# A change to a kernel

A Trainium2 kernel in Tile. Each change is traced through the code before it is run; then its result is given, and at the end why.

## The inputs

From the reference program:

~~~python
kernel_name = 'mk_xattn_ffn_d2_seqx_r4_e822e7'
~~~

The reference program's inputs, by name, type and shape:

~~~text
x: float32 [16, 512, 256]
ctx_1024: float32 [16, 64, 256]
mask_SxS2_bk0: bool [512, 64]
mask_BxS2_bk1: bool [16, 64]
L0_xattn_Wq: float32 [256, 256]
L0_xattn_bq: float32 [256]
L0_xattn_Wk: float32 [256, 256]
L0_xattn_bk: float32 [256]
L0_xattn_Wv: float32 [256, 256]
L0_xattn_bv: float32 [256]
L0_xattn_Wo: float32 [256, 256]
L0_xattn_bo: float32 [256]
L0_ffn_Wr: float32 [256, 8]
L0_ffn_br: float32 [8]
L0_ffn_W_up: float32 [4, 256, 682]
L0_ffn_b_up: float32 [4, 682]
L0_ffn_W_down: float32 [8, 682, 256]
L0_ffn_b_down: float32 [8, 256]
L1_xattn_wq: float32 [256, 256]
L1_xattn_bq: float32 [256]
L1_xattn_wk: float32 [256, 256]
L1_xattn_bk: float32 [256]
L1_xattn_wv: float32 [256, 256]
L1_xattn_bv: float32 [256]
L1_xattn_wo: float32 [256, 256]
L1_xattn_bo: float32 [256]
L1_ffn_Wg: float32 [8, 256, 256]
L1_ffn_Wu: float32 [8, 256, 256]
L1_ffn_Wd: float32 [8, 256, 256]
L1_ffn_Wr: float32 [256, 8]
L1_ffn_temperature: float32 [1]
~~~

## The kernel

This version passes the check below. Parts that the changes do not touch are left out, as marked.

~~~python
import math
from contextlib import ExitStack
import numpy as np
import concourse.bass as bass
import concourse.tile as tile
from concourse import mybir
from concourse.masks import make_identity
from concourse._compat import with_exitstack
F32 = mybir.dt.float32
F32R = mybir.dt.float32r
F16 = mybir.dt.float16
BF16 = mybir.dt.bfloat16
# ... lines 13 to 17 left out
PSUM = bass.MemoryType.PSUM
DRAM = bass.MemoryType.DRAM
P = 128
B, S, D = 16, 512, 256
SK = 64
H, HD = 16, 16
NP = H // 2
VW = 2 * HD + 2
NT = B * S
NJ = S // P
NC = D // P
NE = 8
CAP = NT // NE
# ... lines 31 to 34 left out
FLAST = FCH[-1][1]
ROW = D + NE
I1 = 256
EPS = 1e-5
NEG = -100000000.0
BIG = 1e30
# ... lines 41 to 46 stand in the diff
def bc(ap, axis, shape):
    return ap.unsqueeze(axis).to_broadcast(shape)
@with_exitstack
def xattn_moe_kernel(ctx: ExitStack, tc: tile.TileContext, a: dict, out: bass.AP):
    nc = tc.nc
    const = ctx.enter_context(tc.tile_pool(name="const", bufs=1))
    dram = ctx.enter_context(tc.tile_pool(name="dram", bufs=1, space=DRAM))
    x1_d = dram.tile([NT, D], F32, name="x1_d")
    h1_d = dram.tile([NT, ROW], F32, name="h1_d")
    w1_d = dram.tile([NE, P, 3 * 2 * NC * I1], F32, name="w1_d")
    k_d = [dram.tile([2, B, D, 2 * SK], F32, name=f"k_d{n}") for n in range(2)]
    q_d = [dram.tile([B, 2, D, S], F32, name=f"q_d{n}") for n in range(2)]
    nm_d = [dram.tile([B, 32, S], F32, name=f"nm_d{n}") for n in range(2)]
    ident = const.tile([P, P], F32, name="ident")
    make_identity(nc, ident)
    esh = const.tile([P, 1], F32, name="esh")
    nc.gpsimd.memset(esh, ESH)
    neg = const.tile([P, 1], F32, name="neg")
    nc.gpsimd.memset(neg, NEG)
    ones2 = const.tile([32, 2, SK], F32, name="ones2")
    nc.gpsimd.memset(ones2, 1.0)
    nc.gpsimd.affine_select(
        out=ones2, in_=ones2, pattern=[[-2, 2], [0, SK]], compare_op=ALU.is_ge,
        fill=0.0, base=0, channel_multiplier=1,
    )
    nc.gpsimd.affine_select(
        out=ones2, in_=ones2, pattern=[[2, 2], [0, SK]], compare_op=ALU.is_ge,
# ... lines 74 to 80 left out
    nc.vector.tensor_scalar(odd[:, 0:1], odd[:, 0:1], -1.0, 1.0, ALU.mult, ALU.add)
    users = {}
    def take(t, b):
        assert users.get(id(t)) is None, "still in use"
        users[id(t)] = b
    def leave(t):
        users[id(t)] = None
    def keyed(n, pool, nk, nv):
        lay[n]["kst"], lay[n]["vbd"] = [], []
        for i in range(nk):
            k = pool.tile([P, NP, 2 * SK], F32R, name=f"kst{i}")
            nc.vector.memset(k.bitcast(F32), 0.0)
            nc.vector.tensor_copy(
                k[KR:P], bc(ones2.rearrange("r i k -> r (i k)"), 1, [32, NP, 2 * SK])
            )
            lay[n]["kst"].append(k)
        for i in range(nv):
            v = pool.tile([P, NP, 3, VW], BF16, name=f"vbd{i}")
            nc.vector.memset(v, 0.0)
            nc.vector.memset(v[0:64, :, 0, HD : HD + 1], 1.0)
            nc.vector.memset(v[64:128, :, 0, VW - 1 : VW], 1.0)
            lay[n]["vbd"].append(v)
    lay = {}
    def layer(n, pool):
        w = {}
        for k in "qo":
            for s in "hl":
                w[k + s] = pool.tile([P, NC, D], F32R, name=f"w{k}{s}{n}")
        w["v3"] = pool.tile([P, B // 2, 3, D], BF16, name=f"v3{n}")
        w["bq"] = pool.tile([P, NC], F32, name=f"bq{n}")
        w["bo"] = pool.tile([P, D], F32, name=f"bo{n}")
        lay[n] = w
    def products(ps, pairs):
        last = len(pairs) - 1
        for i, ((lh, ll), (rh, rl)) in enumerate(pairs):
# ... lines 116 to 121 stand in the diff
        ve = wk.tile([P, NJ], F32, tag="ln_ve", name="ln_ve")
        rs = wk.tile([P, NJ], F32, tag="ln_rs", name="ln_rs")
        t = wk.tile([P, NJ], F32, tag="ln_t", name="ln_t")
        for j in range(NJ):
            nc.vector.bn_stats(st[:, j, :], x[:, j, :])
        for j in range(NJ):
            nc.vector.bn_aggr(mv[:, j, :], st[:, j, :])
        v = nc.vector
        v.tensor_scalar(ve, mv[:, :, 1], EPS, None, ALU.add)
        v.tensor_scalar(
            rs.bitcast(I32), ve.bitcast(I32), -0.5, float(0x5F3759DF), ALU.mult, ALU.add
        )
        for _ in range(3):
            v.scalar_tensor_tensor(t, rs, -0.5, rs, ALU.mult, ALU.mult)
            v.tensor_tensor(t, t, ve, ALU.mult)
            v.scalar_tensor_tensor(rs, t, 1.5, rs, ALU.add, ALU.mult)
        if act:
            v.scalar_tensor_tensor(t, mv[:, :, 0], -1.0, rs, ALU.mult, ALU.mult)
# ... lines 140 to 142 left out
                )
        else:
            for j in range(NJ):
                nc.vector.tensor_scalar(
                    h[:, j, :], x[:, j, :], mv[:, j, 0:1], rs[:, j : j + 1], ALU.subtract, ALU.mult
                )
# ... lines 149 to 170 stand in the diff
                for c in range(NC)
            ])
# ... lines 173 to 209 stand in the diff
                    nc.tensor.matmul(
                        sc[:, bass.ts(k, P)], lhsT=T[:KR, p, bass.ts(j, P)], rhs=kst[:KR, p, :],
                        start=True, stop=True,
                    )
# ... lines 214 to 229 stand in the diff
                ps[:32, bass.ts(j, P)], nm[:, j].rearrange("p i s q -> p (i s q)").bitcast(F32), ident
            )
        nmT = wk.tile([32, S], F32, tag="nmT", name="nmT")
        nc.scalar.copy(nmT, ps[:32, :])
        nc.sync.dma_start(out=nm_d[n][b], in_=nmT)
# ... lines 235 to 245 stand in the diff
            if n == 1:
                nc.vector.scalar_tensor_tensor(e, ps, 0.0, penT, ALU.min, ALU.add)
                nc.scalar.activation(e, e, AF.Exp, bias=esh)
            else:
# ... lines 250 to 312 stand in the diff
                    ((oT[0][:, 2 * k + c, :], oT[1][:, 2 * k + c, :]), (w["oh"][:, c, :], w["ol"][:, c, :]))
                    for c in range(NC)
# ... lines 315 to 323 stand in the diff
        nc.sync.dma_start(out=w["bq"], in_=a[f"bq{n}"])
        nc.vector.tensor_scalar(w["bq"], w["bq"], 0.25, None, ALU.mult)
        bk = sp.tile([P, NC], F32, name=f"bk{n}")
        nc.sync.dma_start(out=bk, in_=a[f"bk{n}"])
        bv = sp.tile([P, D], F32, name=f"bv{n}")
        nc.sync.dma_start(out=bv, in_=a[f"bv{n}"].partition_broadcast(P))
        cx = sp.tile([P, NC, B * SK], F32, tag="big", name="cx")
        nc.sync.dma_start(out=cx, in_=a["ctxT"].rearrange("(c p) k -> p c k", p=P))
        cT = [sp.tile([P, NC, B * SK], F32R, tag=f"cT{s}", name=f"cT{s}") for s in "hl"]
        def load(k, hi, lo, scale=1.0):
            t = sp.tile([P, NC, D], F32, tag="wst", name="wst", bufs=2)
            nc.sync.dma_start(out=t, in_=a[f"W{k}{n}"].rearrange("(c p) m -> p c m", p=P))
            nc.scalar.activation(hi, t, AF.Copy, scale=scale)
            nc.vector.scalar_tensor_tensor(lo, t, scale, hi, ALU.mult, ALU.subtract)
        wk_ = [sp.tile([P, NC, D], F32R, tag=f"wk{s}", name=f"wk{s}") for s in "hl"]
        wv_ = [sp.tile([P, NC, D], F32R, tag=f"wv{s}", name=f"wv{s}") for s in "hl"]
        load("k", *wk_)
        for c in range(NC):
            nc.scalar.copy(cT[0][:, c, :], cx[:, c, :])
            nc.vector.tensor_tensor(cT[1][:, c, :], cx[:, c, :], cT[0][:, c, :], ALU.subtract)
        load("q", w["qh"], w["ql"], 0.25)
        yield
        for m in range(NC):
            for half in range(2):
                cols = bass.ts(half, 512)
                ps = bank("k")
                products(ps, [
                    ((wk_[0][:, c, bass.ts(m, P)], wk_[1][:, c, bass.ts(m, P)]), (cT[0][:, c, cols], cT[1][:, c, cols]))
# ... lines 352 to 354 left out
                kf = sp.tile([P, 512], F32, tag="kf", name="kf", bufs=2)
                nc.scalar.activation(kf, ps, AF.Identity, bias=b1)
                kk = [sp.tile([P, 8, 2, SK], F32R, tag=f"kk{s}", name=f"kk{s}", bufs=2) for s in "hl"]
                for i in range(2):
                    o1 = odd[:, i : i + 1]
                    kv = kf.rearrange("p (b k) -> p b k", k=SK)
                    nc.scalar.activation(kk[0][:, :, i], kv, AF.Copy, scale=o1)
                    nc.vector.scalar_tensor_tensor(kk[1][:, :, i], kv, o1, kk[0][:, :, i], ALU.mult, ALU.subtract)
                for s in range(2):
                    nc.sync.dma_start(
                        out=k_d[n][s, bass.ts(half, 8), bass.ts(m, P)].rearrange("b p k -> p b k"),
                        in_=kk[s].rearrange("p b i k -> p b (i k)").bitcast(F32),
                    )
                yield
        load("v", *wv_)
        load("o", w["oh"], w["ol"])
        yield
        for t in range(B // 2):
            ps = bank("v")
            products(ps[:, :D], [
                ((cT[0][:, c, bass.ts(t, P)], cT[1][:, c, bass.ts(t, P)]), (wv_[0][:, c, :], wv_[1][:, c, :]))
                for c in range(NC)
            ])
            v = sp.tile([P, D], F32, tag="vv", name="vv", bufs=2)
            nc.vector.tensor_tensor(v, ps[:, :D], bv, ALU.add)
            nc.vector.tensor_copy(w["v3"][:, t, 0, :], v)
            nc.gpsimd.tensor_tensor(v, v, w["v3"][:, t, 0, :], ALU.subtract)
            nc.vector.tensor_copy(w["v3"][:, t, 1, :], v)
            nc.gpsimd.tensor_tensor(w["v3"][:, t, 2, :], v, w["v3"][:, t, 1, :], ALU.subtract)
            yield
    def copy_dve(o, i):
        nc.vector.tensor_copy(o, i)
    def copy_act(o, i):
        nc.scalar.copy(o, i)
    hp = ctx.enter_context(tc.tile_pool(name="hp", bufs=1))
    gates = hp.tile([P, NJ, NE, B], F32, name="gates")
    with tc.tile_pool(name="wa1", bufs=1) as w1, tc.tile_pool(name="pa", bufs=8, space=PSUM) as pa:
        stack = ctx.enter_context(ExitStack())
        def bank(name):
            return pa.tile([P, 512], F32, tag="bank", name=name)
        layer(0, w1)
        keyed(0, w1, 3, 2)
        with tc.tile_pool(name="setup0", bufs=1) as sp:
            for _ in prepare(0, sp, bank):
                pass
        wk = stack.enter_context(tc.tile_pool(name="wa", bufs=2))
        wr0 = w1.tile([P, NC, NE], F32, name="wr0")
        nc.sync.dma_start(out=wr0, in_=a["Wr0"].rearrange("(c p) e -> p c e", p=P))
# ... lines 403 to 426 stand in the diff
                    nc.tensor.matmul(
                        ps[:, bass.ts(j, NE)], lhsT=hT[:, c, bass.ts(j, P)], rhs=wr0[:, c, :],
                        start=(c == 0), stop=(c == NC - 1),
                    )
            z = wk.tile(sh, F32, tag="z", name="z")
            nc.vector.tensor_tensor(
                z, ps[:, : NJ * NE].rearrange("p (j e) -> p j e", e=NE), bc(br0, 1, sh), ALU.add
            )
            zs = wk.tile([P, NJ], F32, tag="zs", name="zs")
# ... lines 436 to 460 stand in the diff
            tc.tile_pool(name="pb", bufs=8, space=PSUM) as pb:
        def bank(name):
            return pb.tile([P, 512], F32, tag="bank", name=name)
        stackb = ctx.enter_context(ExitStack())
        grp = w1.tile([P, 8, 16], F32, name="grp")
# ... lines 466 to 474 left out
        bup = w1.tile([P, NE // 2, NF], F32, name="bup")
        nc.sync.dma_start(out=bup, in_=a["b_up"])
        def split_w(hi, lo, t):
            nc.scalar.copy(hi, t)
            nc.gpsimd.tensor_tensor(lo, t, hi, ALU.subtract)
        def load_up(g):
            w = [wp.tile([P, NC, F0], F32R, tag=f"wup{s}", name=f"wup{s}") for s in "hl"]
            for c in range(NC):
                t = wp.tile([P, F0], F32, tag="wst", name="wst")
                nc.sync.dma_start(out=t, in_=a["W_up"][g, bass.ts(c, P), :])
                split_w(w[0][:, c, :], w[1][:, c, :], t)
            return w
        def load_down(e):
            w = [wp.tile([P, NF, D], F32R, tag=f"wdn{s}", name=f"wdn{s}") for s in "hl"]
            full = (NF - 1) * FC
            t = wp.tile([P, NF, D], F32, tag="wst2", name="wst2", bufs=1)
# ... lines 491 to 501 left out
        posf = w1.tile([P, NJ, NE, B], F32, name="posf")
        with tc.tile_pool(name="tk", bufs=1) as tk, tc.tile_pool(name="setup1", bufs=1) as sp:
# ... lines 504 to 510 left out
            ps = bank("ps_g")
            for j in range(NJ):
                nc.tensor.transpose(ps[:, bass.ts(j, P)], gates[:, j].rearrange("p e b -> p (e b)"), ident)
            nc.vector.tensor_copy(v.rearrange("r p j -> r j p"), ps.rearrange("r (j p) -> r j p", j=NJ))
            v = v.rearrange("r p j -> r (p j)")
            def over_rows(m, x, name):
                t = bank(name)
                nc.tensor.matmul(t[:, 0:1], lhsT=m, rhs=x, start=True, stop=True)
                return t[:, 0:1]
            kv = prepare(1, sp, bank)
            thr = tk.tile([P, 1], I32, name="thr")
            nc.vector.memset(thr, 0)
            with tc.tile_pool(name="tk2", bufs=2) as t2:
                for bit in range(29, -1, -1):
                    cand = t2.tile([P, 1], I32, tag="cand", name="cand")
                    nc.vector.tensor_scalar(cand, thr, 1 << bit, None, ALU.bitwise_or)
                    ge = t2.tile([P, S], F32, tag="ge", name="ge")
                    cnt = t2.tile([P, 1], F32, tag="cnt", name="cnt")
                    nc.vector.tensor_scalar(
                        ge, v, cand.bitcast(F32), None, ALU.is_ge, ALU.add, accum_out=cnt
# ... lines 531 to 535 left out
                    if bit % 2 == 0:
                        next(kv, None)
            for _ in kv:
                pass
            thf = thr.bitcast(F32)
            gt = tk.tile([P, S], F32, name="gt")
            ngt = tk.tile([P, 1], F32, name="ngt")
            nc.vector.tensor_scalar(gt, v, thf, None, ALU.is_gt, ALU.add, accum_out=ngt)
            eq = tk.tile([P, S], F32, name="eq")
            nc.vector.tensor_scalar(eq, v, thf, None, ALU.is_equal)
            zero = tk.tile([P, S], F32, name="zero")
            nc.gpsimd.memset(zero, 0.0)
            run = tk.tile([P, S], F32, name="run")
            nc.vector.tensor_tensor_scan(run, eq, zero, 0.0, ALU.add, ALU.add)
            room = tk.tile([P, 1], F32, name="room")
            nc.vector.tensor_scalar(room, over_rows(same, ngt, "ps_gt"), -1.0, float(CAP), ALU.mult, ALU.add)
            nc.vector.tensor_tensor(room, room, over_rows(low, run[:, S - 1 : S], "ps_eq"), ALU.subtract)
            sel = tk.tile([P, S], F32, name="sel")
            nc.vector.scalar_tensor_tensor(sel, run, room, eq, ALU.is_le, ALU.mult)
            nc.vector.tensor_tensor(sel, sel, gt, ALU.add)
            run2 = tk.tile([P, S], F32, name="run2")
            nc.vector.tensor_tensor_scan(run2, sel, zero, 0.0, ALU.add, ALU.add)
            off = tk.tile([P, 1], F32, name="off")
            nc.vector.tensor_copy(off, over_rows(low, run2[:, S - 1 : S], "ps_off"))
            slot = tk.tile([P, P, NJ], F32, name="slot")
            nc.vector.scalar_tensor_tensor(
                slot.rearrange("r p j -> r (p j)"), run2, off, sel, ALU.add, ALU.mult
            )
            ps = bank("ps_s")
            for j in range(NJ):
                nc.tensor.transpose(ps[:, bass.ts(j, P)], slot[:, :, j], ident)
            nc.vector.tensor_copy(posf.rearrange("p j e b -> p (j e b)"), ps)
        flat = "p j e b -> p (j e b)"
        posi = w1.tile([P, NJ, NE, B], I32, name="posi")
        lo = w1.tile([P, NJ, NE, B], F16, name="lo")
        hi = w1.tile([P, NJ, NE, B], F16, name="hi")
        part = w1.tile([P, NJ * NE * B], I32, name="part")
# ... lines 573 to 577 left out
        iota = w1.tile([P, P], F16, name="iota")
# ... lines 579 to 586 left out
        blk = w1.tile([P, B], F32, name="blk")
        nc.gpsimd.iota(blk, [[4, B]], base=0, channel_multiplier=0, allow_small_or_imprecise_dtypes=True)
# ... lines 589 to 595 left out
        wk = stackb.enter_context(tc.tile_pool(name="wb", bufs=2))
        wm = stackb.enter_context(tc.tile_pool(name="wbm", bufs=1))
        def select(e):
# ... lines 599 to 626 left out
            idx = wk.tile([P, NS], I32, tag="idx", name="idx", bufs=3)
            nc.vector.scalar_tensor_tensor(idx, pid[:, :NS], 128.0, part, ALU.mult, ALU.add)
            toks = []
            for t in range(NS):
                tok = wk.tile([P, ROW], F32, tag="tok", name="tok", bufs=12)
                nc.gpsimd.indirect_dma_start(
                    out=tok, out_offset=None, in_=h1_d[:, :],
                    in_offset=bass.IndirectOffsetOnAxis(ap=idx[:, t : t + 1], axis=0),
                )
                toks.append(tok)
            return idx, toks
        mids = []
        for i in range(2):
# ... lines 640 to 643 left out
            mids.append((mh, ml))
        def split_expert(e):
            for i, k in enumerate(("Wg", "Wu", "Wd")):
# ... lines 647 to 653 left out
                nc.vector.scalar_tensor_tensor(w[:, 1], t, s, w[:, 0], ALU.mult, ALU.subtract)
# ... lines 655 to 658 left out
                yield
        def background():
            for e in range(NE):
                yield from split_expert(e)
        bg = background()
        chosen = {0: select(0)}
        for e in range(NE):
            if e + 1 < NE:
# ... lines 667 to 671 left out
            idx, toks = chosen.pop(e)
            wup, wdn = wups[g], wdns.pop(e)
            for half in range(CAP // 512):
                tT = [wk.tile([P, NC, 512], F32R, tag=f"tT{s}", name=f"tT{s}") for s in "hl"]
                for c in range(NC):
                    ps = bank("ps_tT")
                    for i in range(4):
                        nc.tensor.transpose(ps[:, bass.ts(i, P)], toks[4 * half + i][:, bass.ts(c, P)], ident)
                    split_ps(tT[0][:, c, :], tT[1][:, c, :], ps)
                mh, ml = mids[half]
                for f, (f0, fs) in enumerate(FCH):
                    ps = bank("ps_up")
# ... lines 684 to 687 left out
                    m = wk.tile([P, 512], F32, tag="m", name="m", bufs=3)
                    nc.scalar.activation(m[:fs], ps[:fs, :], AF.Silu, bias=bup[:fs, g, f : f + 1])
                    nc.scalar.copy(mh[:fs, f, :], m[:fs])
                    nc.vector.tensor_tensor(ml[:fs, f, :], m[:fs], mh[:fs, f, :], ALU.subtract)
                next(bg, None)
                for i in range(4):
                    t = 4 * half + i
                    ps = bank("ps_dn")
                    ks = [fs + 1 if f == NF - 1 else fs for f, (f0, fs) in enumerate(FCH)]
                    products(ps[:, :D], [
                        ((mh[:k, f, bass.ts(i, P)], ml[:k, f, bass.ts(i, P)]), (wdn[0][:k, f, :], wdn[1][:k, f, :]))
                        for f, k in enumerate(ks)
                    ])
                    y = wk.tile([P, D], F32, tag="y", name="y", bufs=4)
                    nc.vector.tensor_scalar(y, ps[:, :D], toks[t][:, D + e : D + e + 1], None, ALU.mult)
                    nc.gpsimd.indirect_dma_start(
                        out=x1_d[:, :],
                        out_offset=bass.IndirectOffsetOnAxis(ap=idx[:, t : t + 1], axis=0),
                        in_=y, in_offset=None, compute_op=ALU.add,
                    )
                next(bg, None)
        for _ in bg:
            pass
        stackb.close()
    with tc.tile_pool(name="wc", bufs=1) as wk, tc.tile_pool(name="wc1", bufs=1) as w1, \
            tc.tile_pool(name="pc", bufs=3, space=PSUM) as pc:
        def bank(name):
            return pc.tile([P, 512], F32, tag="bank", name=name)
        keyed(1, w1, 1, 1)
        wr16 = w1.tile([P, NC, 2 * NE], F32R, name="wr16")
        wrt = w1.tile([P, NC, NE], F32, name="wrt")
        nc.sync.dma_start(out=wrt, in_=a["Wr1"].rearrange("(c p) e -> p c e", p=P))
        nc.vector.tensor_copy(wr16[:, :, 0:NE], wrt)
        nc.vector.tensor_tensor(wr16[:, :, NE:], wrt, wr16[:, :, 0:NE], ALU.subtract)
        rtemp = w1.tile([P, 1], F32, name="rtemp")
        nc.sync.dma_start(out=rtemp, in_=a["temperature"].partition_broadcast(P))
        nc.vector.reciprocal(rtemp, rtemp)
        nc.vector.tensor_scalar(rtemp, rtemp, -1.0, None, ALU.mult)
        hq8 = w1.tile([P, NJ, SK], U8, name="hq8")
        nc.sync.dma_start(out=hq8, in_=a["mask_q"].rearrange("(p j) k -> p j k", j=NJ))
        hq = w1.tile([P, NJ, SK], F32, name="hq")
        nc.vector.tensor_scalar(hq, hq8, -1.0, 1.0, ALU.mult, ALU.add)
        hb8 = w1.tile([P, B, SK], U8, name="hb8")
# ... lines 731 to 734 left out
        hb = w1.tile([P, B, SK], BF16, name="hb")
        nc.vector.tensor_scalar(hb, hb8, -1.0, 1.0, ALU.mult, ALU.add)
        def hidden(wk, b):
            hi = wk.tile([P, NJ, SK], I32, tag="hid", name="hid")
            hf = wk.tile([P, NJ, SK], F32, tag="hidf", name="hidf")
            sh = [P, NJ, SK]
            nc.vector.tensor_tensor(hf, hq, bc(hb[:, b, :], 1, sh), ALU.max)
# ... lines 742 to 744 left out
            nc.vector.tensor_scalar(al, al, BIG, -BIG, ALU.mult, ALU.add)
            pen = wk.tile([P, NJ, 2, SK], F32, tag="pen", name="pen")
            for i in range(2):
                nc.gpsimd.tensor_tensor(pen[:, :, i, :], hf, bc(al, 2, sh), ALU.mult)
            return hi, pen
        before = w1.tile([P, NE, NE], F32, name="before")
        nc.gpsimd.memset(before, 1.0)
        nc.gpsimd.affine_select(
            out=before, in_=before, pattern=[[1, NE], [-1, NE]], compare_op=ALU.is_gt,
            fill=0.0, base=0, channel_multiplier=0,
# ... lines 755 to 761 stand in the diff
            nc.vector.tensor_scalar(inh, z, rtemp, 80.0, ALU.mult, ALU.min)
            nc.scalar.activation(inh, inh, AF.Exp)
            nc.vector.tensor_scalar(inh, inh, 1.0, None, ALU.add)
            nc.vector.reciprocal(inh, inh)
            zone = small("r_zone")
            nc.vector.tensor_scalar(zone, inh, GOLDEN_UPPER, None, ALU.is_le)
            nc.vector.scalar_tensor_tensor(zone, inh, GOLDEN_LOWER, zone, ALU.is_ge, ALU.mult)
            dist = small("r_dist")
            nc.vector.tensor_scalar(dist, inh, GOLDEN_CENTER, None, ALU.subtract)
            nc.vector.scalar_tensor_tensor(dist, dist, -1.0, dist, ALU.mult, ALU.max)
            wt = wk.tile(sh, F32, tag="r_w", name="r_w", bufs=2)
            nc.scalar.activation(wt, dist, AF.Exp, scale=-1.0 / 0.1)
# ... lines 774 to 787 stand in the diff
            sums = small("r_sum", [P, NJ])
            def normalise(t):
                nc.vector.tensor_reduce(sums, t, AX.X, ALU.add)
                nc.vector.tensor_scalar(sums, sums, 1e-8, None, ALU.max)
# ... lines 792 to 821 stand in the diff
                nc.tensor.matmul(
                    ps[:NE, :], lhsT=wr16[:, c, :NE], rhs=hT[1][:, c, :], start=False, stop=(c == NC - 1)
# ... lines 824 to 830 stand in the diff
            zv = ps[:, : NJ * 2 * NE].rearrange("p (j s e) -> p s j e", s=2, e=NE)
# ... lines 832 to 839 stand in the diff
            nc.sync.dma_start(
                out=w.rearrange("p m s c i -> p (m s c i)").bitcast(F32), in_=w1_d[e]
# ... lines 842 to 863 stand in the diff
                        js = bass.ts(2 * jj + k, P)
                        products(ps[:, bass.ts(k, D)], [
                            ((hh[i][0][:, js], hh[i][1][:, js]), (w[:, 2, 0, i, :], w[:, 2, 1, i, :]))
                            for i in range(NC)
                        ])
                    for k in range(2):
                        j = 2 * jj + k
                        nc.vector.scalar_tensor_tensor(
# ... lines 872 to 878 stand in the diff
                    gu = []
                    for m in range(2):
                        ps = pc.tile([P, 512], F32, tag="gu", name="gu", bufs=3)
                        products(ps, [
                            ((w[:, m, 0, c, bass.ts(i, P)], w[:, m, 1, c, bass.ts(i, P)]), (hT[0][:, c, :], hT[1][:, c, :]))
                            for c in range(NC)
                        ])
                        gu.append(ps)
                    th = wk.tile([P, S], F32, tag="th", name="th", bufs=2)
                    nc.scalar.activation(th, gu[0], AF.Tanh, scale=0.5)
                    nc.vector.scalar_tensor_tensor(th, th, 1.0, gu[0], ALU.add, ALU.mult)
                    nc.vector.tensor_tensor(th, th, gu[1], ALU.mult)
                    hs = [wk.tile([P, S], F32R, tag=f"hh{s}", name=f"hh{s}", bufs=4) for s in "hl"]
# ... lines 892 to 906 stand in the diff
def kernel(**inputs):
    import concourse.bacc as bacc
    from concourse.bass_utils import run_bass_kernel_spmd
    i = {k: np.asarray(v) for k, v in inputs.items()}
    host = {
        "x": i["x"],
        "ctxT": i["ctx_1024"].reshape(B * SK, D).T,
# ... lines 914 to 916 left out
    for n in range(2):
        for k in "qkvo":
            host[f"W{k}{n}"] = i[f"L0_xattn_W{k}"] if n == 0 else i[f"L1_xattn_w{k}"].T
# ... lines 920 to 923 left out
    bup = np.zeros((NE // 2, P, NF), np.float32)
    for f, (f0, fs) in enumerate(FCH):
# ... lines 926 to 935 left out
    out = nc.dram_tensor("out_0", (B, S, D), F32, kind="ExternalOutput").ap()
# ... lines 937 to 940 left out
~~~

## The check

Each version is built for the chip and then run in the instruction-level simulator with its race detector on. The run must end, and the outputs must be finite and agree with the reference within bounds. A version can fail by a data race, a semaphore race, a deadlock, NaN or inf, wrong values, a read of memory that it has not written, or a refusal by the build. The simulator fills memory that was never written with NaN and refuses most reads of bytes that still belong to an earlier tile. Tile gives a tile its slot at its first write; tiles of one tag take their slots in the order in which the code first writes them, while other ready work may be reordered; a deadlock over slots is found when the kernel is built. The race detector takes semaphore waits and drains, with what follows from them, as order. Queue order serves between TensorE's matmuls and transposes, except in the row-tile case below; on another engine it does not order a compute instruction's write after an earlier compute instruction's read, whatever the distance. It also counts as data races, when nothing orders them, two engines on one PSUM bank and 32-partition quadrant, reads included; two matmuls from different row tiles of one tiling mode into one bank and quadrant; and two Pool instructions in which different Q7 cores both read or both write the same 16 partitions, the cores being counted from each operand's start partition. A wait on an engine's compute instruction covers its earlier compute instructions. Most reads of SBUF or PSUM bytes last written under another tensor's name are refused, padding included.

## Change 1, to the kernel above

~~~diff
--- before.py
+++ after.py
@@ -41,6 +41,17 @@
 KR = 96
 KM = 4
 ESH = 15 * math.log(2.0)
+LAG1, START1 = 80, 126
+TIMES1 = {
+    "ln": (17, 1), "hT": (25, 1), "q": (29, 2), "kst": (32, 1), "sc": (43, 1.5), "pen": (55, 1), "nm": (58, 1),
+    "vbd": (65, 1), "sT": (66, 1.5), "av": (81, 1.5), "ln2": (96, 1), "h2T": (106, 1), "zT": (111, 1), "z": (114, 1),
+    "route": (117, 2),
+}
+LAG0 = 19
+TIMES0 = {
+    "ln": (4, 1), "hT": (12, 1), "q": (16, 1), "kst": (19, 1), "sc": (27, 1), "nm": (38, 1), "vbd": (44, 1),
+    "sT": (45, 1), "av": (57, 1), "ln2": (68, 1), "h2T": (75, 1), "r": (79, 1),
+}
 GOLDEN_CENTER = 1.0 / math.e
 GOLDEN_LOWER = 0.5 - math.log(4.0 / 3.0)
 GOLDEN_UPPER = 0.5
@@ -116,6 +127,14 @@
             nc.tensor.matmul(ps, lhsT=lh, rhs=rl, start=(i == 0), stop=False)
             nc.tensor.matmul(ps, lhsT=ll, rhs=rh, start=False, stop=False)
             nc.tensor.matmul(ps, lhsT=lh, rhs=rh, start=False, stop=(i == last))
+    def clock(times):
+        now = [0]
+        def at(name, i=0):
+            t0, step = times[name]
+            while now[0] < t0 + i * step:
+                now[0] += 1
+                yield True
+        return at
     def layernorm(wk, x, h, act):
         st = wk.tile([P, NJ, 6], F32, tag="ln_st", name="ln_st")
         mv = wk.tile([P, NJ, 2], F32, tag="ln_mv", name="ln_mv")
@@ -149,22 +168,23 @@
     def split_ps(hi, lo, ps):
         nc.scalar.copy(hi, ps)
         nc.vector.tensor_tensor(lo, ps, hi, ALU.subtract)
-    def attention(n, b, wk, bank, acc, opt):
+    def attention(n, b, wk, bank, acc, opt, at):
         w = lay[n]
+        kst, vbd = w["kst"][b % len(w["kst"])], w["vbd"][b % len(w["vbd"])]
+        yield from at("ln")
         h = wk.tile([P, NJ, D], F32, tag="h", name="h", bufs=1)
         layernorm(wk, acc, h, opt["act"])
         nc.gpsimd.tensor_tensor(acc, acc, bc(w["bo"], 1, [P, NJ, D]), ALU.add)
-        for _ in range(opt["gaps"][0]):
-            yield
         hT = [wk.tile([P, NC, S], F32R, tag=f"hT{s}", name=f"hT{s}", bufs=1) for s in "hl"]
         for c in range(NC):
+            yield from at("hT", c)
             ps = bank("hT")
             for j in range(NJ):
                 nc.tensor.transpose(ps[:, bass.ts(j, P)], h[:, j, bass.ts(c, P)], ident)
             split_ps(hT[0][:, c, :], hT[1][:, c, :], ps)
-            yield
         q = [wk.tile([P, NC, S], F32R, tag=f"q{s}", name=f"q{s}", bufs=1) for s in "hl"]
         for m in range(NC):
+            yield from at("q", m)
             ps = bank("q")
             products(ps, [
                 ((w["qh"][:, c, bass.ts(m, P)], w["ql"][:, c, bass.ts(m, P)]), (hT[0][:, c, :], hT[1][:, c, :]))
@@ -173,37 +193,25 @@
             bq = w["bq"][:, m : m + 1]
             nc.scalar.activation(q[0][:, m, :], ps, AF.Identity, bias=bq)
             nc.vector.scalar_tensor_tensor(q[1][:, m, :], ps, bq, q[0][:, m, :], ALU.add, ALU.subtract)
-            if m == NC - 1:
-                for s in range(2):
-                    nc.sync.dma_start(
-                        out=q_d[n][b, s].rearrange("(m p) t -> p m t", p=P), in_=q[s].bitcast(F32)
-                    )
-            yield
+        for s in range(2):
+            nc.sync.dma_start(out=q_d[n][b, s].rearrange("(m p) t -> p m t", p=P), in_=q[s].bitcast(F32))
         T = wk.tile([P, NP, S], F32R, tag="T", name="T", bufs=opt["T"])
-        kst, vbd = w["kst"][b % len(w["kst"])], w["vbd"][b % len(w["vbd"])]
+        for i, s in enumerate((0, 1, 0)):
+            nc.sync.dma_start(
+                out=T[bass.ts(i, 32)].bitcast(F32), in_=q_d[n][b, s].rearrange("(q r) t -> r q t", r=32)
+            )
+        yield from at("kst")
         take(kst, b)
         for i, s in enumerate((0, 0, 1)):
             nc.sync.dma_start(
                 out=kst[bass.ts(i, 32)].bitcast(F32), in_=k_d[n][s, b].rearrange("(q r) k -> r q k", r=32)
             )
-        for i, s in enumerate((0, 1, 0)):
-            nc.sync.dma_start(
-                out=T[bass.ts(i, 32)].bitcast(F32), in_=q_d[n][b, s].rearrange("(q r) t -> r q t", r=32)
-            )
-        hidden, penT = None, None
-        if n == 1:
-            hidden, pen = opt["hidden"](wk, b)
-            ps = bank("pen")
-            for j in range(NJ):
-                nc.tensor.transpose(ps[:, bass.ts(j, P)], pen[:, j].rearrange("p i k -> p (i k)"), ident)
-            penT = wk.tile([P, S], F32, tag="penT", name="penT")
-            nc.scalar.copy(penT, ps)
-        for _ in range(opt["gaps"][1]):
-            yield
+        hidden = opt["hidden"](wk, b) if n == 1 else None
         mx = wk.tile([P, NJ, H], F32, tag="mx", name="mx")
         nm = wk.tile([P, NJ, 2, 2, NP], F32R, tag="nm", name="nm")
         for j in range(NJ):
             for g in range(2):
+                yield from at("sc", 2 * j + g)
                 sc = bank("sc")
                 for k in range(4):
                     p = 4 * g + k
@@ -214,16 +222,26 @@
                 scv = sc.rearrange("p (h k) -> p h k", k=SK)
                 if n == 1:
                     nc.vector.copy_predicated(
-                        scv, bc(hidden[:, j, :], 1, [P, 8, SK]), bc(neg, 2, [P, 8, SK])
+                        scv, bc(hidden[0][:, j, :], 1, [P, 8, SK]), bc(neg, 2, [P, 8, SK])
                     )
                 nc.vector.tensor_reduce(mx[:, j, bass.ts(g, 8)], scv, AX.X, ALU.max)
-                yield
         for i in range(2):
             m = mx.rearrange("p j (q i) -> p i j q", i=2)[:, i]
             nc.vector.tensor_scalar(nm[:, :, i, 0, :], m, -1.0, None, ALU.mult)
         for i in range(2):
             m = mx.rearrange("p j (q i) -> p i j q", i=2)[:, i]
             nc.vector.scalar_tensor_tensor(nm[:, :, i, 1, :], m, -1.0, nm[:, :, i, 0, :], ALU.mult, ALU.subtract)
+        penT = None
+        if n == 1:
+            yield from at("pen")
+            ps = bank("pen")
+            for j in range(NJ):
+                nc.tensor.transpose(
+                    ps[:, bass.ts(j, P)], hidden[1][:, j].rearrange("p i k -> p (i k)"), ident
+                )
+            penT = wk.tile([P, S], F32, tag="penT", name="penT")
+            nc.scalar.copy(penT, ps)
+        yield from at("nm")
         ps = bank("nm")
         for j in range(NJ):
             nc.tensor.transpose(
@@ -235,11 +253,16 @@
         nc.sync.dma_start(
             out=T[KR : KR + KM].bitcast(F32), in_=nm_d[n][b].rearrange("(r q) t -> r q t", q=NP)
         )
-        for _ in range(opt["gaps"][2]):
-            yield
-        eh = wk.tile([P, NP, S], F16, tag="eh", name="eh")
-        el = wk.tile([P, NP, S], F16, tag="el", name="el")
+        yield from at("vbd")
+        take(vbd, b)
+        rows = bass.ts(b % 2, SK)
+        vsrc = w["v3"][rows, b // 2].rearrange("k t (q i d) -> k i q t d", i=2, d=HD)
+        nc.vector.tensor_copy(vbd[0:64, :, :, 0:HD], vsrc[:, 0])
+        nc.vector.tensor_copy(vbd[64:128, :, :, HD + 1 : VW - 1], vsrc[:, 1])
+        eh = wk.tile([P, NP, S], F16, tag="eh", name="eh", bufs=opt["e"])
+        el = wk.tile([P, NP, S], F16, tag="el", name="el", bufs=opt["e"])
         for p in range(NP):
+            yield from at("sT", p)
             ps = bank("sT")
             nc.tensor.matmul(ps, lhsT=kst[: KR + KM, p, :], rhs=T[: KR + KM, p, :], start=True, stop=True)
             e = wk.tile([P, S], F32, tag="e", name="e", bufs=3)
@@ -250,63 +273,54 @@
                 nc.scalar.activation(e, ps, AF.Exp, bias=esh)
             opt["copy_e"](eh[:, p, :], e)
             nc.gpsimd.tensor_tensor(el[:, p, :], e, eh[:, p, :], ALU.subtract)
-            if p == 4:
-                take(vbd, b)
-                rows = bass.ts(b % 2, SK)
-                vsrc = w["v3"][rows, b // 2].rearrange("k t (q i d) -> k i q t d", i=2, d=HD)
-                nc.vector.tensor_copy(vbd[0:64, :, :, 0:HD], vsrc[:, 0])
-                nc.vector.tensor_copy(vbd[64:128, :, :, HD + 1 : VW - 1], vsrc[:, 1])
-            yield
         leave(kst)
-        yield
-        for jj in range(NJ // 2):
-            o = wk.tile([P, 2, D], F32, tag="o", name="o")
-            for k in range(2):
-                j = 2 * jj + k
-                js = bass.ts(j, P)
-                ov = o[:, k, :].rearrange("p (h d) -> p h d", d=HD)
-                if opt["wide"]:
-                    for g in range(2):
-                        av = bank("av")[:, : 4 * 3 * VW].rearrange("p (q w) -> p q w", q=4)
-                        for i in range(4):
-                            p = 4 * g + i
-                            vb = vbd[:, p].rearrange("k t w -> k (t w)")
-                            nc.tensor.matmul(av[:, i], lhsT=eh[:, p, js], rhs=vb, start=True, stop=False)
-                            nc.tensor.matmul(
-                                av[:, i, : 2 * VW], lhsT=el[:, p, js], rhs=vb[:, : 2 * VW], start=False, stop=True
-                            )
-                        avv = av.rearrange("p q (t i d) -> p t q i d", t=3, i=2)
-                        rc = wk.tile([P, 8], F32, tag="rc", name="rc")
-                        og = ov[:, bass.ts(g, 8), :]
-                        og4 = og.rearrange("p (q i) d -> p q i d", i=2)
-                        nc.vector.reciprocal(rc.rearrange("p (q i) -> p q i", i=2), avv[:, 0, :, :, HD])
-                        nc.vector.tensor_copy(og4, avv[:, 2, :, :, :HD])
-                        nc.vector.tensor_tensor(og4, avv[:, 1, :, :, :HD], og4, ALU.add)
-                        nc.vector.tensor_tensor(og4, avv[:, 0, :, :, :HD], og4, ALU.add)
-                        nc.vector.tensor_tensor(og, og, bc(rc, 2, [P, 8, HD]), ALU.mult)
-                        yield
-                else:
-                    av = bank("av")
-                    for p in range(NP):
-                        terms = [(eh, 2), (el, 1), (eh, 1), (el, 0), (eh, 0)]
-                        for i, (t, v) in enumerate(terms):
-                            nc.tensor.matmul(
-                                av[:, bass.ts(p, VW)], lhsT=t[:, p, js], rhs=vbd[:, p, v, :],
-                                start=(i == 0), stop=(i == len(terms) - 1),
-                            )
-                    avv = av[:, : H * (HD + 1)].rearrange("p (h d) -> p h d", d=HD + 1)
-                    rc = wk.tile([P, H], F32, tag="rc", name="rc")
-                    nc.vector.reciprocal(rc, avv[:, :, HD])
-                    nc.vector.tensor_tensor(ov, avv[:, :, 0:HD], bc(rc, 2, [P, H, HD]), ALU.mult)
-                    yield
-            yield
+        os = [wk.tile([P, 2, D], F32, tag="o", name="o", bufs=2) for _ in range(NJ // 2)]
+        def values(j):
+            js = bass.ts(j, P)
+            ov = os[j // 2][:, j % 2, :].rearrange("p (h d) -> p h d", d=HD)
+            if opt["wide"]:
+                for g in range(2):
+                    av = bank("av")[:, : 4 * 3 * VW].rearrange("p (q w) -> p q w", q=4)
+                    for i in range(4):
+                        p = 4 * g + i
+                        vb = vbd[:, p].rearrange("k t w -> k (t w)")
+                        nc.tensor.matmul(av[:, i], lhsT=eh[:, p, js], rhs=vb, start=True, stop=False)
+                        nc.tensor.matmul(
+                            av[:, i, : 2 * VW], lhsT=el[:, p, js], rhs=vb[:, : 2 * VW], start=False, stop=True
+                        )
+                    avv = av.rearrange("p q (t i d) -> p t q i d", t=3, i=2)
+                    rc = wk.tile([P, 8], F32, tag="rc", name="rc", bufs=2)
+                    og = ov[:, bass.ts(g, 8), :]
+                    og4 = og.rearrange("p (q i) d -> p q i d", i=2)
+                    nc.vector.reciprocal(rc.rearrange("p (q i) -> p q i", i=2), avv[:, 0, :, :, HD])
+                    nc.vector.tensor_copy(og4, avv[:, 2, :, :, :HD])
+                    nc.vector.tensor_tensor(og4, avv[:, 1, :, :, :HD], og4, ALU.add)
+                    nc.vector.tensor_tensor(og4, avv[:, 0, :, :, :HD], og4, ALU.add)
+                    nc.vector.tensor_tensor(og, og, bc(rc, 2, [P, 8, HD]), ALU.mult)
+            else:
+                av = bank("av")
+                for p in range(NP):
+                    terms = [(eh, 2), (el, 1), (eh, 1), (el, 0), (eh, 0)]
+                    for i, (t, v) in enumerate(terms):
+                        nc.tensor.matmul(
+                            av[:, bass.ts(p, VW)], lhsT=t[:, p, js], rhs=vbd[:, p, v, :],
+                            start=(i == 0), stop=(i == len(terms) - 1),
+                        )
+                avv = av[:, : H * (HD + 1)].rearrange("p (h d) -> p h d", d=HD + 1)
+                rc = wk.tile([P, H], F32, tag="rc", name="rc", bufs=2)
+                nc.vector.reciprocal(rc, avv[:, :, HD])
+                nc.vector.tensor_tensor(ov, avv[:, :, 0:HD], bc(rc, 2, [P, H, HD]), ALU.mult)
+        oTs = {}
+        def turned(jj):
             ps = bank("oT")
             for k in range(2):
                 for c in range(NC):
-                    nc.tensor.transpose(ps[:, bass.ts(2 * k + c, P)], o[:, k, bass.ts(c, P)], ident)
-            oT = [wk.tile([P, 2 * NC, P], F32R, tag=f"oT{s}", name=f"oT{s}") for s in "hl"]
+                    nc.tensor.transpose(ps[:, bass.ts(2 * k + c, P)], os[jj][:, k, bass.ts(c, P)], ident)
+            oT = [wk.tile([P, 2 * NC, P], F32R, tag=f"oT{s}", name=f"oT{s}", bufs=2) for s in "hl"]
             split_ps(oT[0].rearrange("p a t -> p (a t)"), oT[1].rearrange("p a t -> p (a t)"), ps)
-            yield
+            oTs[jj] = oT
+        def projected(jj):
+            oT = oTs.pop(jj)
             ps = bank("o")
             for k in range(2):
                 products(ps[:, bass.ts(k, D)], [
@@ -315,9 +329,13 @@
                 ])
             av2 = acc[:, 2 * jj : 2 * jj + 2, :].rearrange("p j d -> p (j d)")
             nc.vector.tensor_tensor(av2, ps, av2, ALU.add)
-            if jj == NJ // 2 - 1:
+        for i, (f, x) in enumerate((
+            (values, 0), (values, 1), (values, 2), (turned, 0), (values, 3), (projected, 0), (turned, 1), (projected, 1)
+        )):
+            yield from at("av", i)
+            f(x)
+            if i == 4:
                 leave(vbd)
-            yield
     def prepare(n, sp, bank):
         w = lay[n]
         nc.sync.dma_start(out=w["bo"], in_=a[f"bo{n}"].partition_broadcast(P))
@@ -403,24 +421,24 @@
         br0 = w1.tile([P, NE], F32, name="br0")
         nc.sync.dma_start(out=br0, in_=a["br0"].partition_broadcast(P))
         sh = [P, NJ, NE]
-        opt0 = {"act": True, "copy_e": copy_act, "wide": False, "T": 3, "gaps": (2, 6, 5)}
+        opt0 = {"act": True, "copy_e": copy_act, "wide": False, "T": 2, "e": 2}
         def block(b):
+            at = clock(TIMES0)
             acc = wk.tile([P, NJ, D], F32, tag="acc", name="acc", bufs=5)
             nc.sync.dma_start(out=acc, in_=a["x"][b].rearrange("(p j) d -> p j d", j=NJ))
-            yield from attention(0, b, wk, bank, acc, opt0)
+            yield from attention(0, b, wk, bank, acc, opt0, at)
+            yield from at("ln2")
             nc.sync.dma_start(out=x1_d[bass.ts(b, S), :].rearrange("(p j) d -> p j d", j=NJ), in_=acc)
             h1 = wk.tile([P, NJ, ROW], F32, tag="h1", name="h1", bufs=1)
             layernorm(wk, acc, h1[:, :, 0:D], True)
-            yield
-            yield
-            yield
             hT = wk.tile([P, NC, S], F32, tag="h1T", name="h1T", bufs=1)
             for c in range(NC):
+                yield from at("h2T", c)
                 ps = bank("h1T")
                 for j in range(NJ):
                     nc.tensor.transpose(ps[:, bass.ts(j, P)], h1[:, j, bass.ts(c, P)], ident)
                 nc.scalar.copy(hT[:, c, :], ps)
-                yield
+            yield from at("r")
             ps = bank("r")
             for j in range(NJ):
                 for c in range(NC):
@@ -436,25 +454,18 @@
             nc.vector.tensor_reduce(zs, z, AX.X, ALU.max)
             nc.gpsimd.tensor_tensor(z, z, bc(zs, 2, sh), ALU.subtract)
             nc.scalar.activation(z, z, AF.Exp)
-            yield
             zr = wk.tile([P, NJ], F32, tag="zr", name="zr")
             nc.vector.tensor_reduce(zr, z, AX.X, ALU.add)
             nc.vector.reciprocal(zr, zr)
             nc.gpsimd.tensor_tensor(h1[:, :, D:ROW], z, bc(zr, 2, sh), ALU.mult)
             nc.gpsimd.tensor_tensor(gates[:, :, :, b], z, bc(zr, 2, sh), ALU.mult)
             nc.sync.dma_start(out=h1_d[bass.ts(b, S), :].rearrange("(p j) d -> p j d", j=NJ), in_=h1)
-            yield
-        def pipeline(gens, lag):
-            active, tick = [], 0
-            gens = list(gens)
-            while gens or active:
-                if gens and tick % lag == 0:
-                    active.append(gens.pop(0))
-                for g in list(active):
-                    if next(g, "end") == "end":
-                        active.remove(g)
-                tick += 1
-        pipeline([block(b) for b in range(B)], 12)
+        active, todo, tick = [], [block(b) for b in range(B)], 0
+        while todo or active:
+            if todo and tick % LAG0 == 0:
+                active.append(todo.pop(0))
+            active = [g for g in active if next(g, None) is not None]
+            tick += 1
         stack.close()
     layer(1, ctx.enter_context(tc.tile_pool(name="lay1", bufs=1)))
     with tc.tile_pool(name="wb1", bufs=1) as w1, tc.tile_pool(name="wbw", bufs=2) as wp, \
@@ -755,7 +766,7 @@
         )
         sh = [P, NJ, NE]
         sh4 = [P, NJ, NE, NE]
-        def routing(z):
+        def routing(z, at):
             def small(name, shape=sh):
                 return wk.tile(shape, F32, tag=name, name=name)
             inh = small("r_inh")
@@ -774,14 +785,14 @@
             fb = small("r_fb")
             nc.scalar.activation(fb, dist, AF.Exp, scale=-1.0 / 0.3)
             nc.gpsimd.tensor_tensor(wt, wt, zone, ALU.mult)
-            yield
+            yield from at("route", 0)
             c1, c2 = small("r_c1", sh4), small("r_c2", sh4)
             other, own = bc(fb, 2, sh4), bc(fb, 3, sh4)
             nc.vector.tensor_tensor(c1, other, own, ALU.is_gt)
             nc.vector.tensor_tensor(c2, other, own, ALU.is_equal)
             nc.gpsimd.tensor_tensor(c2, c2, bc(before, 1, sh4), ALU.mult)
             nc.gpsimd.tensor_tensor(c1, c1, c2, ALU.add)
-            yield
+            yield from at("route", 1)
             rank = small("r_rank")
             nc.vector.tensor_reduce(rank, c1, AX.X, ALU.add)
             nc.vector.scalar_tensor_tensor(fb, rank, 1.5, fb, ALU.is_lt, ALU.mult)
@@ -792,30 +803,31 @@
                 nc.vector.reciprocal(sums, sums)
                 nc.vector.tensor_tensor(t, t, bc(sums, 2, sh), ALU.mult)
             normalise(fb)
-            yield
+            yield from at("route", 2)
             none = small("r_none", [P, NJ])
             nc.vector.tensor_reduce(none, wt, AX.X, ALU.add)
             nc.vector.tensor_scalar(none, none, 1e-8, None, ALU.is_lt)
             nc.vector.tensor_tensor(fb, fb, bc(none, 2, sh), ALU.mult)
             nc.vector.tensor_tensor(wt, wt, fb, ALU.add)
             normalise(wt)
-            yield
             return wt
-        opt1 = {"act": False, "copy_e": copy_act, "wide": True, "hidden": hidden, "T": 1, "gaps": (2, 6, 5)}
+        opt1 = {"act": False, "copy_e": copy_act, "wide": True, "hidden": hidden, "T": 1, "e": 1}
         def attended(b, res):
             acc = wk.tile([P, NJ, D], F32, tag="acc", name="acc", bufs=3)
             nc.sync.dma_start(out=acc, in_=x1_d[bass.ts(b, S), :].rearrange("(p j) d -> p j d", j=NJ))
-            yield from attention(1, b, wk, bank, acc, opt1)
-            h3 = wk.tile([P, NJ, D], F32, tag="h", name="h3")
+            at = clock(TIMES1)
+            yield from attention(1, b, wk, bank, acc, opt1, at)
+            yield from at("ln2")
+            h3 = wk.tile([P, NJ, D], F32, tag="h3", name="h3", bufs=1)
             layernorm(wk, acc, h3, False)
-            yield
             hT = [wk.tile([P, NC, S], F32R, tag=f"h3T{s}", name=f"h3T{s}", bufs=2) for s in "hl"]
             for c in range(NC):
+                yield from at("h2T", c)
                 ps = bank("h3T")
                 for j in range(NJ):
                     nc.tensor.transpose(ps[:, bass.ts(j, P)], h3[:, j, bass.ts(c, P)], ident)
                 split_ps(hT[0][:, c, :], hT[1][:, c, :], ps)
-                yield
+            yield from at("zT")
             ps = bank("zT")
             for c in range(NC):
                 nc.tensor.matmul(ps[: 2 * NE, :], lhsT=wr16[:, c, :], rhs=hT[0][:, c, :], start=(c == 0), stop=False)
@@ -824,7 +836,7 @@
                 )
             zT = wk.tile([2 * NE, S], F32, tag="zT", name="zT")
             nc.scalar.copy(zT, ps[: 2 * NE, :])
-            yield
+            yield from at("z")
             ps = bank("z")
             for j in range(NJ):
                 nc.tensor.transpose(ps[:, bass.ts(j, 2 * NE)], zT[:, bass.ts(j, P)], ident[: 2 * NE, : 2 * NE])
@@ -832,8 +844,7 @@
             z = wk.tile(sh, F32, tag="z", name="z")
             nc.vector.tensor_copy(z, zv[:, 1])
             nc.vector.tensor_tensor(z, zv[:, 0], z, ALU.add)
-            yield
-            wt = yield from routing(z)
+            wt = yield from routing(z, at)
             res[b] = (acc, hT, wt)
         def weights(e):
             w = wk.tile([P, 3, 2, NC, I1], F32R, tag="wexp", name="wexp", bufs=2)
@@ -842,22 +853,27 @@
             )
             return w
         res = {}
-        for _ in attended(0, res):
-            pass
-        NSTEP = 66
+        todo, active = list(range(B)), []
+        tick = [-START1]
+        def advance(k):
+            stop = tick[0] + k
+            while tick[0] < stop:
+                while todo and tick[0] >= LAG1 * todo[0] - START1:
+                    active.append(attended(todo.pop(0), res))
+                active[:] = [g for g in active if next(g, None) is not None]
+                tick[0] += 1
+        advance(START1)
         w = weights(0)
         for b in range(B):
+            while b not in res:
+                advance(1)
             acc, hT, wt = res.pop(b)
-            nxt = attended(b + 1, res) if b + 1 < B else iter(())
-            state = [0.0]
-            def advance(k):
-                state[0] += k
-                while state[0] >= 1:
-                    state[0] -= 1
-                    next(nxt, None)
-            pend = None
-            def down(pend):
-                hh, w, e = pend
+            due = [LAG1 * b]
+            def step(k):
+                due[0] += k * LAG1 / (NE * 6)
+                if due[0] > tick[0]:
+                    advance(due[0] - tick[0])
+            def down(hh, w, e):
                 for jj in range(NJ // 2):
                     ps = pc.tile([P, 512], F32, tag="dn", name="dn", bufs=2)
                     for k in range(2):
@@ -872,7 +888,8 @@
                             acc[:, j, :], ps[:, bass.ts(k, D)], wt[:, j, e : e + 1], acc[:, j, :],
                             ALU.mult, ALU.add,
                         )
-                    advance(NSTEP / 32)
+                    step(1)
+            pend = None
             for e in range(NE):
                 hh = []
                 for i in range(NC):
@@ -892,15 +909,13 @@
                     nc.scalar.copy(hs[0], th)
                     nc.gpsimd.tensor_tensor(hs[1], th, hs[0], ALU.subtract)
                     hh.append(hs)
-                    advance(NSTEP / 32)
+                    step(2)
                 if pend is not None:
-                    down(pend)
+                    down(*pend)
                 pend = (hh, w, e)
                 if e + 1 < NE or b + 1 < B:
                     w = weights((e + 1) % NE)
-            down(pend)
-            for _ in nxt:
-                pass
+            down(*pend)
             nc.sync.dma_start(out=out[b].rearrange("(p j) d -> p j d", j=NJ), in_=acc)
 def _columns(v):
     return np.ascontiguousarray(np.asarray(v).reshape(NC, P).T)
~~~

### Trace

1. Hunks, in order.
 - Constants: `LAG1, START1 = 80, 126`, `TIMES1`, `LAG0 = 19`, `TIMES0`.
 - `clock`: a per-block counter, whose `at(name, i)` yields `True` until the scheduled tick.
 - `attention`: a new `at` argument; the gaps and bare yields are gone. The T loads move ahead of `take(kst, b)`, the pen transpose moves after the scores, and the `vbd` fill moves before the sT loop. `eh`/`el` take `bufs=opt["e"]`; tags `o`, `rc`, `oTh`, `oTl` take `bufs=2`. The output stage becomes `values`, `turned`, `projected`, driven by an eight-entry list.
 - Phase 0: `"T": 2, "e": 2`, clocked blocks, a start every 19 ticks.
 - `routing(z, at)`; `opt1` with `"e": 1`; tag `h3` separate from `h`.
 - Last phase: a global `tick` from -126, `advance`, `step`, `down(hh, w, e)`.

2. Clock semantics. On a block's first `next`, `now` goes 0→1 and yields; on the call at local tick k it holds k on entry. Code after `at(name)` with target T therefore runs at local tick ceil(T). The loops drop a generator when `next(g, None) is not None` is false. Would a bare `yield` (None) drop one early? Every yield left in `attention`, `block`, `attended` and `routing` comes from `at`, which yields `True`. `prepare` and `split_expert` still yield None, but their users discard the value. `return wt` arrives through `wt = yield from routing(z, at)`. Closed.

3. Phase 0 `take`/`leave`. `kst`: taken at 19, left after sT index 7 at 45+7=52, so held 33 ticks. There are three (`keyed(0, w1, 3, 2)`), so reuse comes after 57. `vbd`: taken at 44, left at av index 4, tick 61, held 17 against 38. The assertion cannot fire.

4. Phase 0 slots, where the danger is a first write coded before the last reader of the tile it displaces.
 - `acc`, bufs 5: written at local 0, last used at 68; block b+5 starts at 95.
 - `h`, bufs 1: 4 to 13, next at 23.
 - `hTh/l`, bufs 1: 12 to 17, next at 31.
 - `q`, bufs 1: 16 to 17, next at 35.
 - `T`, reduced from 3 to 2: first write at 17 (right after q index 1), last read at 52. Block b+2 writes at 17+38=55. This is the tight one, 3 ticks clear.
 - `eh`/`el`: 45 to 61, against 83.
 - `h1`, bufs 1: 68 to 79, next at 87. `h1T`: 75 to 79, next at 94.
 
 All are satisfiable in code order.

5. Output stage order. The list gives values 0, 1, 2, turned 0, values 3, projected 0, turned 1, projected 1. `turned(0)` reads `os[0]` after values 0 and 1; `turned(1)` reads `os[1]` after values 2 (index 2) and 3 (index 4). `oTs.pop(0)` at index 5 follows `oTs[0]` at index 3. `leave(vbd)` at `i == 4` follows `values(3)`, the last vbd reader. The two `o` tiles are first written at `values(0)` and `values(2)`, in slot order, and the next block reaches them at least 19 ticks later. Both oT pairs fit in 2 slots. Each PSUM bank is filled and consumed inside one step.

6. Moved T and kst loads. T rows 0..95 come from `q_d`, written just above by DMAs. The Trainium skill (DMA: Bandwidth & Descriptors) warns that the same queue does not order a DMA that reads what an earlier one wrote; the completion semaphore is needed. Tile tracks the DRAM tile and issues that wait. Rows 96..99 come from `nm_d` before any sT matmul, whose lhsT/rhs stop at `KR + KM` = 100. The score matmuls read only `:KR`. kst rows 96 upward were set by `keyed`. No unwritten byte is read.

7. Moved pen. `hidden` is now the pair; `hidden[0]` feeds `copy_predicated` and `hidden[1]` feeds the transpose, matching `return hi, pen`. `penT` is written at 55 and read in sT from 66. For n=0, `hidden` is None and both uses sit behind `if n == 1`. Closed.

8. Moved `vbd` fill. It writes all three terms of both diagonal blocks before `values(0)`; the ones columns at HD and VW-1 are untouched by the slices `0:HD` and `HD + 1 : VW - 1`. The earlier block's readers are coded before it (step 3), so tracking orders the overwrite.

9. Last phase timing. Block b starts at tick 80b-126 and ends at local 117+2·2=121, tick 80b-5. `advance(START1)` runs -126..-1, so block 0 is in `res` and block 1 has begun at -46. Per expert, `step` gets 2+2 from the i loop and 1+1 from `down`, 6 in all; over eight experts, including the final `down`, 48·80/48 = 80. `due` runs 80b to 80b+80; float rounding can cost one extra tick only.

10. Last phase slots.
 - `acc`, bufs 3: first written 80b-126, last read by the out DMA near 80b+80; block b+3 writes at 80b+114.
 - `h3T`, bufs 2: 80b-20 to about 80b+70; b+2 at 80b+140.
 - `r_w`, bufs 2: 80b-12 to 80b+80; b+2 at 80b+148.
 - `T`, bufs 1: local 31 to 77 (66+10.5 rounds up), next 111.
 - `eh`/`el`, bufs 1: 66 to 87, next 146. `h`: 17 to 26, next 97. `h3`: 96 to 107.
 - `hid`: 32 to 54, next 112. `penT`: 55 to 77, next 135.
 - Shared `ln_*`, bufs 1: ln2 of b at local 96, ln of b+1 at 97, each finished within its step.
 - `kst`, one: 32 to 77. `vbd`, one: 65 to 87. Both under 80.
 
 Does `wexp` (bufs 2) still turn over? `weights(e+1)` comes after `down` of e-1, so yes. `hh`, bufs 4, holds two experts. PSUM: 3 bank + 3 gu + 2 dn = 8 banks.

11. Space in the last phase. Growth: `o` 2 KiB, oT 4 KiB, `h3` 4 KiB. Rough total of `wc`: acc 12, h and h3 8, hT 8, q 8, T 16, hidden/pen/penT/nmT 8, e 6, eh/el 16, o 4, oT 8, h3T 16, zT and routing about 5, wexp 24, th 4, hh 16, small 1, giving about 160 KiB. Adding lay1 about 21, wc1 about 10.3, gates 2 and const about 1.3 gives some 195 KiB, against about 208 KiB usable in the Trainium skill's SBUF page. It fits by more than 5 KiB. Phase 0 shrinks by one T, 16 KiB.

12. Closures. `down` reads `acc` and `wt` of the current b, and its `w` is a parameter, so the freshly loaded weights do not replace it. `values` and its siblings are called only in their own generator. `advance` mutates `active[:]` and is never re-entered from a generator. Phase 0's `tick` int is rebound as a list before `advance` is used. No new engine operand appears.

13. Weighing. No fault was found. The riskiest new access is the phase 0 write of T with two slots, closed by first write at 55 against last read at 52. Next is the single `kst`, closed by 45 held ticks against a lag of 80. The small residue is the unseen lines and the space estimate. The forecast is that the version runs and agrees.

Verdict before the run: it passes the check (chance of passing: 90 in 100).

### Result

The version passed the check.

## Why change 1 passed

A near version deadlocked:

~~~text
DeadlockException: Deadlock detected!
Tile wexp_13654 (needed by I-13655, InstDMACopy from kernel.py::851) is waiting for a slot of tag 'wexp' (without tag= or offset=, a tile's tag is its name) of pool 'wc' (bufs=2); all of that tag's slots are held by wexp_13470, wexp_13551.
Tile acc_14954 (needed by I-14955, InstDMACopy from kernel.py::817) is waiting for a slot of tag 'acc' (without tag= or offset=, a tile's tag is its name) of pool 'wc' (bufs=3); all of that tag's slots are held by acc_12875, acc_13102, acc_13853.
[cut]
~~~

From that version to this one:

~~~diff
--- before.py
+++ after.py
@@ -819,5 +819,5 @@
             yield from attention(1, b, wk, bank, acc, opt1, at)
             yield from at("ln2")
-            h3 = wk.tile([P, NJ, D], F32, tag="h", name="h3", bufs=1)
+            h3 = wk.tile([P, NJ, D], F32, tag="h3", name="h3", bufs=1)
             layernorm(wk, acc, h3, False)
             hT = [wk.tile([P, NC, S], F32R, tag=f"h3T{s}", name=f"h3T{s}", bufs=2) for s in "hl"]
~~~

The easiest place to break is the last phase, where two `attended` generators now overlap. Block b writes `h3` at local tick 96 and transposes it at 106 and 107. With `LAG1` = 80, block b+1 writes its `h` at 17, which is b's tick 97, and transposes it into `bank("hT")` at b's ticks 105 and 106.

The near version kept `tag="h"` with `bufs=1` for `h3`. There `h` of b+1 waits for the transposes of `h3`. Those write `bank("h3T")`, whose tile shares the tag "bank" and comes after the first `bank("hT")` in code order. That bank's first write needs `h` of b+1, so the wait closes on itself. The rule is that a tag's tiles are first written in code order.

The printed message names only `wexp` and `acc`. They are likely downstream: stalled attention leaves all three `acc` slots and both `wexp` slots held. The `h` wait is likely in the cut part.

`tag="h3"` gives `h3` its own slot. `h` is then held 17 to 26 against a next write at 97, and `h3` 96 to 107 against 176. The old kernel also shared the tag safely, because `for _ in nxt: pass` finished one `attended` before the next began.

The trace in hindsight. The forecast was right. Step 10 decided it: "`h`: 17 to 26, next 97. `h3`: 96 to 107" is the separation that holds. The trace did not say that one shared slot would have overlapped there. Step 13 ranked phase 0's `T` as the riskiest access, with three ticks to spare, and `kst` next, while the near version shows that the `h`/`h3` pair was a real trap. The pass settles the space estimate of step 11 and the left-out lines for the checker; it settles nothing about the chip.

To carry over. When a schedule change lets successive blocks overlap, list every tag written at two points of one block, and compare its later hold with the next block's earlier write and with the code order of the shared PSUM tag.
